# A change to a kernel

A Trainium2 kernel in raw Bass. Each change is traced through the code before it is run; then its result is given, and at the end why.

## The inputs

From the reference program:

~~~python
kernel_name = 'mk_lm_tower_d2_tok_ids2048_r4_48239a'
~~~

The reference program's inputs, by name, type and shape:

~~~text
x: int32 [8, 256]
L0_tok_Wq: float32 [4, 512, 128]
L0_tok_Wk: float32 [4, 512, 128]
L0_attn_Wr: float32 [2048, 512]
L0_attn_Wk: float32 [2048, 512]
L0_attn_Wv: float32 [2048, 512]
L0_attn_Wo: float32 [512, 2048]
L0_attn_time_decay: float32 [16, 128]
L0_attn_time_first: float32 [16, 128]
L0_attn_time_mix_k: float32 [1, 1, 512]
L0_attn_time_mix_v: float32 [1, 1, 512]
L0_attn_time_mix_r: float32 [1, 1, 512]
L0_ffn_w1: float32 [2048, 512]
L0_ffn_b1: float32 [2048]
L0_ffn_w2: float32 [512, 2048]
L0_ffn_b2: float32 [512]
L1_attn_Wq: float32 [512, 2048]
L1_attn_Wk: float32 [512, 2048]
L1_attn_Wv: float32 [512, 2048]
L1_attn_Wo: float32 [2048, 512]
L1_ffn_lut: float32 [16]
L1_ffn_gate_idx: int32 [1376, 512]
L1_ffn_up_idx: int32 [1376, 512]
L1_ffn_down_idx: int32 [512, 1376]
~~~

## The kernel

This version passes the check below. Parts that the changes do not touch are left out, as marked.

~~~python
from contextlib import ExitStack
import concourse.bass as bass
from concourse import mybir
ALU = mybir.AluOpType
ACT = mybir.ActivationFunctionType
AX = mybir.AxisListType
F32 = mybir.dt.float32
F16 = mybir.dt.float16
BF16 = mybir.dt.bfloat16
I32 = mybir.dt.int32
I16 = mybir.dt.int16
P = 128
B, S, D = 8, 256, 512
KT = D // P
NTOK = B * S
NT = NTOK // P
CH = 512
NC = NTOK // CH
TPC = CH // P
LAYERS = 4
HEADS = 16
FF = 2048
GLU = 1376
PW = 2048
# ... lines 25 to 27 left out
R_GROUPS = HEADS // RG
F_GROUPS = FF // (4 * P)
# ... lines 30 to 35 left out
WORK = 7430
DEC = 256
# ... lines 38 to 41 left out
RW_PIECES = 2 * R_GROUPS
RW_UNITS = NC * R_GROUPS
RW_SLOT = [(0, 3, 1, 2)[q % 4] for q in range(RW_UNITS - R_GROUPS)] + [(0, 3, 2)[q % 3] for q in range(R_GROUPS)]
P_RW = LAYERS // 2
# ... lines 46 to 50 left out
K_ID, K_MASK, K_IOTA, K_ROW, K_PET, K_PE = 0, 128, 256, 260, 772, 1796
N_CONST = K_PE + 2 * D
PASSES = ((0, 0), (0, 1), (1, 0))
def build(nc, a):
    with ExitStack() as ctx:
        def sb(name, shape, dt):
            return ctx.enter_context(nc.sbuf_tensor(name, shape, dt))
        def sem(name):
            return ctx.enter_context(nc.semaphore(name))
        h = sb("h", [P, NT, D], F32)
        planes = sb("planes", [P, 6, KT * NTOK], F16)
# ... lines 62 to 69 stand in the diff
        lutx = sb("lutx", [P, 8], I32)
        stat = sb("stat", [P, TPC, 6], F32)
        mv = sb("mv", [P, NT, 2], F32)
        rstd = sb("rstd", [P, NT], F32)
        half = sb("half", [P, TPC], F32)
        wsum = sb("wsum", [P, 8], F32)
# ... lines 76 to 79 left out
        work = sb("work", [P, WORK], F32)
        ps = ctx.enter_context(nc.psum_tensor("ps", [P, 8, 512], F32))
        dec_dram = a["glu_dec"]
        rw16 = nc.dram_tensor("rw16", (P, RW_PIECES, 2 * PW), F16, kind="Internal").ap()
        def w32(at, n):
            return work[:, at:at + n]
        def w16(at, n):
            return work[:, at:at + n // 2].bitcast(F16)
        def act_T(plane):
            return planes[:, plane, :].rearrange("p (k t) -> p k t", k=KT)
        tokT = [act_T(0), act_T(1)]
# ... lines 91 to 97 stand in the diff
        pT = [w16(1792 + i * 384, 768) for i in range(2)]
        b2row = planes[:, 4, :].bitcast(F32).rearrange("p (k t) -> p k t", k=KT)[:, 0:2, (NC - 1) * CH // 2:NC * CH // 2]
        tok_tmp = [w32(2560 + i * 512, 512) for i in range(4)]
        stg_full = [sem(f"stg_full{i}") for i in range(2)]
        consts_in, rest_in, b2_in = (sem(x) for x in (
            "consts_in", "rest_in", "b2_in"))
        w_ready = sem("w_ready")
        setup_done, abs_done, wsum_ps, scale_done, b2_added = (sem(x) for x in (
# ... lines 106 to 121 stand in the diff
            "mix_tmp", "mix_y", "mix_hi", "mix_lo"))
        r_ps, k2_ps, v_ps = (sem(x) for x in (
            "r_ps", "k2_ps", "v_ps"))
        r_sb, k_sb, kv_sb, scan_done, s_sb, o32_sb, o_hi, o_lo = (sem(x) for x in (
            "r_sb", "k_sb", "kv_sb", "scan_done", "s_sb", "o32_sb", "o_hi", "o_lo"))
        rw_hi, rw_lo, rw_out, rw_acc = (sem(x) for x in (
            "rw_hi", "rw_lo", "rw_out", "rw_acc"))
        rw_stored = [sem(f"rw_stored{i}") for i in range(2)]
# ... lines 130 to 146 left out
        te, ve, se, ge = nc.tensor, nc.vector, nc.scalar, nc.gpsimd
# ... lines 148 to 158 left out
        def pe_project(u, bank, done, w, x, between=None):
            for kt in range(KT):
                if kt == 1 and between is not None:
                    between()
                for n, (i, j) in enumerate(PASSES):
                    mm = te.matmul(ps[:, bank, :], w(i, kt), x(j, kt), start=(kt == 0 and n == 0),
                                   stop=(kt == KT - 1 and n == 2))
            mm.then_inc(done, 1)
        def pe_scores(pe, u):
            pe.wait_ge(q_split, u + 1)
            pe.wait_ge(k_split, u + 1)
            for b in range(2):
                t0 = b * S
# ... lines 172 to 182 stand in the diff
            for b in range(2):
                for i in range(3):
                    at = b * 384 + i * P
                    mm = te.transpose(ps[:, 4 + b, i * P:i * P + P], prob[:, at:at + P], ident[:, :])
            mm.then_inc(pT_ps, 1)
        def act_q(act, u):
            act.wait_ge(q_ps, u + 1)
            se.activation(qs[0], ps[:, 0, :], ACT.Copy, scale=SCALE).then_inc(q_hi, 1)
        def act_k(act, u):
            act.wait_ge(k_ps, u + 1)
            se.activation(ks[0], ps[:, 1, :], ACT.Copy).then_inc(k_hi, 1)
        def dve_q(dve, u):
            dve.wait_ge(q_hi, u + 1)
            ve.scalar_tensor_tensor(qs[1], ps[:, 0, :], SCALE, qs[0], ALU.mult, ALU.subtract).then_inc(q_split, 1)
        def dve_k(dve, u):
            dve.wait_ge(k_hi, u + 1)
# ... lines 199 to 204 stand in the diff
            act.wait_ge(row_max, u + 1)
            for b in range(2):
                se.activation(prob[:, b * 384:b * 384 + P], ps[:, 2, b * P:b * P + P], ACT.Exp,
                              bias=nmax[:, b:b + 1], accum_out=rsum[:, b:b + 1])
                last = se.activation(prob[:, b * 384 + P:b * 384 + 384], ps[:, 3, b * S:b * S + S], ACT.Exp,
                                     bias=nmax[:, 2 + b:3 + b], accum_out=rsum[:, 2 + b:3 + b])
            last.then_inc(exps, 1)
        def dve_norm(dve, u):
            dve.wait_ge(exps, u + 1)
            ve.reciprocal(rinv[:, :], rsum[:, :]).then_inc(inv_sum, 1)
            dve.wait_ge(inv_sum, u + 1)
            for b in range(2):
                x = prob[:, b * 384:b * 384 + P]
                ve.tensor_scalar(x, x, rinv[:, b:b + 1], None, ALU.mult)
                x = prob[:, b * 384 + P:b * 384 + 384]
                last = ve.tensor_scalar(x, x, rinv[:, 2 + b:3 + b], None, ALU.mult)
            last.then_inc(probs, 1)
        pT_view = ps[:, 4:6, 0:384]
        def act_pT(act, u):
            act.wait_ge(pT_ps, u + 1)
            se.activation(pT[0].rearrange("p (b k) -> p b k", b=2), pT_view, ACT.Copy).then_inc(pT_hi, 1)
        def dve_pT(dve, u):
# ... lines 227 to 282 stand in the diff
            if 4 <= e < 48:
                return ps[:, 3 if e < 44 else 6, :]
            return ps[:, (6 if e < 4 else 4) + e % 2, :]
        def middle(plane, kt):
            at = kt * NTOK + CH
            return planes[:, plane, at:at + 2 * CH].bitcast(F32)
        def ln_dve_chunk(dve, f, c, chain):
            for j in range(TPC):
                ins = ve.bn_stats(stat[:, j, :], h[:, c * TPC + j, :])
# ... lines 292 to 330 left out
        def ln_chunk(eng, part, f, c):
            for j in range(TPC):
                part(eng, f, c, j)
        def last_pair(eng, p, pairs):
            return eng.If(p > pairs - 2)
        def first_pair(eng, p):
            return eng.If(p < 1)
# ... lines 338 to 348 left out
        def x_buf(c):
            at = w32(3584, 4 * 514) if c == 0 else stg_flat[:, 0:4 * 514]
            return at.rearrange("p (k b t) -> p k b t", k=KT, b=2)
# ... lines 352 to 606 left out
        def split(pool, k, before, dst, nth, n=PW):
# ... lines 608 to 617 left out
        FF_LAG, FF_BUF = 4, 6
# ... lines 619 to 747 left out
        MU = LAYERS * NC
        vT = [[planes[:, 4, (q * 2 + i) * 2048:(q * 2 + i) * 2048 + 2048].rearrange("p (t d) -> p t d", t=TPC) for i in range(2)] for q in range(2)]
        oH = [[[planes[:, 5, ((q * 4 + j) * 2 + i) * 512:((q * 4 + j) * 2 + i) * 512 + 512] for i in range(2)] for j in range(4)] for q in range(2)]
        VB, OB, FB = 7, 6, 7
        def mo_u(p, s, j):
            return p * 32 + MU + 4 * s + j
        def mo_q(pe, p, s, j, which, between=None):
# ... lines 755 to 782 left out
        TAIL_BANK = [FB, 0, 1, 2]
# ... lines 784 to 857 left out
        def mo_dve_acc(dve, p, s, tt, bank=FB):
# ... lines 859 to 956 left out
        def mix_dve(dve, c, kt):
            def lo(x):
                dve.wait_ge(mix_hi, x + 1)
                ve.tensor_tensor(mix_dst(x, 1), mix_out(x), mix_dst(x, 0), ALU.subtract).then_inc(mix_lo, 1)
# ... lines 961 to 967 left out
            for w in range(3):
# ... lines 969 to 971 left out
                col = (C_MR, C_MK, C_MV)[w] + kt
                ve.scalar_tensor_tensor(mix_out(e).rearrange("p (b t) -> p b t", b=2), mix_t(c, q % 2),
                                        par[:, col:col + 1], x[:, kt, :, 0:256], ALU.mult, ALU.add).then_inc(mix_y, 1)
                if w > 0:
                    lo(e - 1)
            lo(e)
        def mix_act(act, c, kt):
# ... lines 979 to 1082 stand in the diff
                    if s < 7:
                        nxt(eng, p, s + 1)
                    else:
# ... lines 1086 to 1111 stand in the diff
            sp.dma_start(tok_cols[:, CH:NTOK], a["tok_cols"][:, CH:NTOK]).then_inc(rest_in, 16)
            for i in range(1, LAYERS):
                if i >= 2:
                    sp.wait_ge(w_ready, i - 1)
                sp.dma_start(stg[:, i % 2, 0:1024], a["tok_w"][i]).then_inc(stg_full[i % 2], 16)
            def load_rw32(j):
                sp.dma_start(stg[:, 0, :], a["rw_w"][j]).then_inc(stg_full[0], 16)
            def load_ff(i):
                sp.dma_start(stg[:, i % 2, :], a["ff_w"][i]).then_inc(stg_full[i % 2], 16)
            def load_abs(i):
                sp.dma_start(stg[:, 1, :], a["ff_w"][i]).then_inc(stg_full[1], 16)
            sp.wait_ge(w_ready, LAYERS - 1)
# ... lines 1124 to 1148 stand in the diff
                g = q % R_GROUPS
                if RW_SLOT[q] < 2:
                    at = 8192 if RW_SLOT[q] == 0 else 0
                    dst = wa[:, at:at + 8192].rearrange("p (a n) -> p a n", a=2)
                    src = rw16[:, 2 * g:2 * g + 2, :]
                else:
                    x = 2 * RW_SLOT[q] - 2
                    dst = planes[:, x:x + 2, :].rearrange("p a (k t) -> p (a k) t", k=KT)[:, :, CH:3 * CH]
# ... lines 1157 to 1162 stand in the diff
                sp.wait_ge(dec_chain, i * DEC_OPS + 3 + 1)
                if i < DEC_BLOCKS - 1:
# ... lines 1165 to 1205 left out
            for i in range(6):
# ... lines 1207 to 1211 left out
                sp.wait_ge(w_ready, WR_GL + i - 1)
                sp.dma_start(stg[:, i % 2, 0:n], dec_dram[:, at:at + n]).then_inc(stg_full[i % 2], 16)
# ... lines 1214 to 1217 left out
            sp.wait_ge(out_sem, 16 * NC)
        @block.gpsimd
# ... lines 1220 to 1236 stand in the diff
            def slot_free(slot):
                last = max(q for q in range(RW_UNITS) if RW_SLOT[q] == slot)
                pool.wait_ge(rw_out, RG * (last + 1))
# ... lines 1240 to 1274 left out
            gl_w(1)
            for b in range(GDEC_BLOCKS):
# ... lines 1277 to 1292 stand in the diff
            rw_act_all(act)
            ff_act_all(act)
            act.wait_ge(g_lo, NF)
            act_q(act, MU)
            act_k(act, MU)
# ... lines 1298 to 1309 left out
        def _(dve):
            k = [0]
            def chain(ins):
# ... lines 1313 to 1319 stand in the diff
            ve.memset(wsc[:, :], 0.0).then_inc(rw_stored[1], 16)
            ve.memset(rsum[:, :], 0.0).then_inc(dec_out, 16)
            ve.memset(stat[:, :, :], 0.0).then_inc(dec_chain, 1)
# ... lines 1323 to 1371 stand in the diff
            for b in range(2):
                for x in (kv_buf, s_buf):
                    ins = ve.memset(x[:, b, 0:1], 0.0)
# ... lines 1375 to 1422 left out
                    gdec_step(t, 4 + j)
            for j in range(TPC):
# ... lines 1425 to 1436 stand in the diff
            ff_pe(pe)
            pe.wait_ge(ff_acc, TPC * NC)
            mo_v(pe, 0, 0, 0)
            pe_scores(pe, MU)
# ... lines 1441 to 1488 left out
    parts, at = [], 0
# ... lines 1490 to 1505 left out
    consts = np.concatenate([
        np.eye(P, dtype=f), np.where(i[None, :] > i[:, None], f(-1e30), f(0)),
        (i[:, None] + P * np.arange(KT)[None, :]).astype(f),
        np.broadcast_to(np.arange(D, dtype=f), (P, D)), flat(rows(enc.T, S)), flat(rows(enc, D))], axis=1)
# ... lines 1510 to 1522 left out
~~~

## The check

Each version is built for the chip and then run in the instruction-level simulator with its race detector on. The run must end, and the outputs must be finite and agree with the reference within bounds. A version can fail by a data race, a semaphore race, a deadlock, NaN or inf, wrong values, a read of memory that it has not written, or a refusal by the build. The simulator fills memory that was never written with NaN and refuses most reads of bytes that still belong to an earlier tile.

## Change 1, to the kernel above

~~~diff
--- before.py
+++ after.py
@@ -62,8 +62,7 @@
         wa = sb("wa", [P, 16384], F16)
         stg = sb("stg", [P, 2, PW], F32)
         ident = sb("ident", [P, P], F32)
-        identb = sb("identb", [P, P], BF16)
-        maskb = sb("maskb", [P, P], BF16)
+        causal = sb("causal", [P, P], F32)
         par = sb("par", [P, N_PAR], F32)
         wdec = sb("wdec", [P, HEADS], F32)
         wtmp = sb("wtmp", [P, HEADS], F32)
@@ -91,7 +90,7 @@
         def encR(half_, tt):
             at = (tt % TPC) * NTOK + (tt // TPC) * CH
             return planes[:, 2 + half_, at:at + D]
-        setup32 = planes[:, 4:6, :].rearrange("p a b -> p (a b)").bitcast(F32)
+        h_flat = h.rearrange("p t d -> p (t d)")
         qs = [w16(i * 256, CH) for i in range(2)]
         ks = [w16(512 + i * 256, CH) for i in range(2)]
         prob = w32(1024, 768)
@@ -106,16 +105,20 @@
             "setup_done", "abs_done", "wsum_ps", "scale_done", "b2_added"))
         dve_chain, act_chain, pool_chain, dec_chain = (sem(x) for x in (
             "dve_chain", "act_chain", "pool_chain", "dec_chain"))
-        enc32, enc_hi, enc_lo, enc_lo_rows = (sem(x) for x in (
-            "enc32", "enc_hi", "enc_lo", "enc_lo_rows"))
+        enc32, enc_hi, enc_lo, row32, row_hi, row_lo = (sem(x) for x in (
+            "enc32", "enc_hi", "enc_lo", "row32", "row_hi", "row_lo"))
+        ew_ps, ew_hi, ew_lo, p1_hi, p1_lo = (sem(x) for x in (
+            "ew_ps", "ew_hi", "ew_lo", "p1_hi", "p1_lo"))
+        pt_ps, pt_hi, pt_lo, pr_ps, pr_hi, pr_lo = (sem(x) for x in (
+            "pt_ps", "pt_hi", "pt_lo", "pr_ps", "pr_hi", "pr_lo"))
         q_ps, k_ps, q_hi, k_hi, q_split, k_split = (sem(x) for x in (
             "q_ps", "k_ps", "q_hi", "k_hi", "q_split", "k_split"))
-        scored, row_max, exps, inv_sum, probs = (sem(x) for x in (
-            "scored", "row_max", "exps", "inv_sum", "probs"))
+        scored, masked, row_max, exps, inv_sum, probs = (sem(x) for x in (
+            "scored", "masked", "row_max", "exps", "inv_sum", "probs"))
         pT_ps, pT_hi, pT_split = (sem(x) for x in (
             "pT_ps", "pT_hi", "pT_split"))
-        to_ps, to_hi, to_free = (sem(x) for x in (
-            "to_ps", "to_hi", "to_free"))
+        to_ps, to_free = (sem(x) for x in (
+            "to_ps", "to_free"))
         ln_stat, ln_rstd, ln_x_ready, ln_T, ln_hi, ln_done = (sem(x) for x in (
             "ln_stat", "ln_rstd", "ln_x_ready", "ln_T", "ln_hi", "ln_done"))
         mix_tmp, mix_y, mix_hi, mix_lo = (sem(x) for x in (
@@ -172,11 +175,9 @@
                 first = ps[:, 2, b * P:b * P + P]
                 second = ps[:, 3, b * S:b * S + S]
                 for n, (i, j) in enumerate(PASSES):
-                    te.matmul(first, qs[i][:, t0:t0 + P], ks[j][:, t0:t0 + P], start=(n == 0), stop=False)
-                te.matmul(first, identb[:, :], maskb[:, :], start=False, stop=True)
+                    te.matmul(first, qs[i][:, t0:t0 + P], ks[j][:, t0:t0 + P], start=(n == 0), stop=(n == 2))
                 for n, (i, j) in enumerate(PASSES):
-                    te.matmul(second, qs[i][:, t0 + P:t0 + S], ks[j][:, t0:t0 + S], start=(n == 0), stop=False)
-                mm = te.matmul(second[:, P:S], identb[:, :], maskb[:, :], start=False, stop=True)
+                    mm = te.matmul(second, qs[i][:, t0 + P:t0 + S], ks[j][:, t0:t0 + S], start=(n == 0), stop=(n == 2))
             mm.then_inc(scored, 1)
         def pe_transpose_probs(pe, u):
             pe.wait_ge(probs, u + 1)
@@ -199,6 +200,11 @@
             ve.tensor_tensor(ks[1], ps[:, 1, :], ks[0], ALU.subtract).then_inc(k_split, 1)
         def dve_max(dve, u):
             dve.wait_ge(scored, u + 1)
+            mask = causal.rearrange("p (b k) -> p b k", b=1).to_broadcast([P, 2, P])
+            for x in (ps[:, 2, 0:S].rearrange("p (b k) -> p b k", b=2), ps[:, 3, :].rearrange("p (b k) -> p b k", b=2)[:, :, P:S]):
+                ins = ve.tensor_tensor(x, x, mask, ALU.add)
+            ins.then_inc(masked, 1)
+            dve.wait_ge(masked, u + 1)
             ve.tensor_reduce(nmax[:, 0:2], ps[:, 2, 0:S].rearrange("p (b k) -> p b k", b=2), AX.X, ALU.max, negate=True)
             ve.tensor_reduce(nmax[:, 2:4], ps[:, 3, :].rearrange("p (b k) -> p b k", b=2), AX.X, ALU.max, negate=True).then_inc(row_max, 1)
         def act_exp(act, u):
@@ -227,56 +233,131 @@
             dve.wait_ge(pT_hi, u + 1)
             ve.tensor_tensor(pT[1].rearrange("p (b k) -> p b k", b=2), pT_view,
                              pT[0].rearrange("p (b k) -> p b k", b=2), ALU.subtract).then_inc(pT_split, 1)
-        def tok_project(pe, l, u, c, q, bank, done):
+        TOK = [(0, 0), (0, 1), (1, 0), (0, 2), (1, 1), (2, 0), (0, 3), (1, 2), (2, 1), (3, 0), (1, 3), (2, 2), (3, 1), (2, 3), (3, 2), (3, 3)]
+        def nth(l, c, layers):
+            return sum(x in layers for x, _ in TOK[:TOK.index((l, c)) + 1])
+        OUT_AT = [TOK.index((LAYERS - 1, c)) + 1 for c in range(NC)]
+        def outs_before(u):
+            return TPC * sum(x < u for x in OUT_AT)
+        LN_UNIT = OUT_AT[0] + 2
+        TOK_W = wa[:, 8192:16384].rearrange("p (i l q k d) -> p i l q k d", i=2, l=LAYERS, q=2, k=KT)
+        def chunk_rows(half_, c, which):
+            return act_T(4 + half_)[:, which:which + 3:2, c * CH:c * CH + 384]
+        def p_rows(half_, c, b):
+            return act_T(4 + half_)[:, 2 * b, c * CH:c * CH + 384]
+        def p_cols(half_, c, b):
+            return act_T(4 + half_)[:, 2 * b + 1, c * CH:c * CH + 384]
+        def ew_tile(l, half_, tt):
+            at = l % 2 * 8192 + tt * 512 + half_ * 256
+            return h16[:, at:at + 256]
+        def ew_pair(l, half_, c, b):
+            at = l % 2 * 8192 + (c * TPC + 2 * b) * 512
+            return h16[:, at:at + 1024].rearrange("p (t i d) -> p t i d", t=2, i=2)[:, :, half_, :]
+        h16 = h_flat.bitcast(F16)
+        def tok_project0(pe, u, c, q, bank, done):
             if q == 0:
-                pe.wait_ge(enc_lo, 4 * (c + 1))
-                if c == 0:
-                    pe.wait_ge(w_ready, l + 1)
-            base = 8192
-            def w(i, kt):
-                at = base + i * 4096 + q * 512 + kt * P
-                if isinstance(l, int):
-                    return wa[:, at + l * 1024:at + l * 1024 + P]
-                return wa[:, bass.ds(l * 1024 + at, P)]
-            pe_project(u, bank, done, w, lambda j, kt: tokT[j][:, kt, c * CH:c * CH + CH])
-        TOK_OUT = [("T", i) for i in range(KT)] + [("R", i) for i in (1, 0, 3, 2)]
-        TOK_BANK = [0, 1, 6, 7] * 2
-        def tok_out_mm(pe, u, c, last_layer):
+                pe.wait_ge(enc_lo, KT * (c + 1))
+                pe.wait_ge(w_ready, 1)
+            pe_project(u, bank, done, lambda i, kt: TOK_W[:, i, 0, q, kt, :], lambda j, kt: tokT[j][:, kt, c * CH:c * CH + CH])
+        def tok_project(pe, u):
+            l, c = TOK[u]
+            if u > OUT_AT[0]:
+                pe.wait_ge(to_free, outs_before(u - 1))
+            if l == 0:
+                tok_project0(pe, u, c, 0, 0, q_ps)
+                tok_project0(pe, u, c, 1, 1, k_ps)
+                return
+            if l == 1:
+                pe.wait_ge(pT_split, TOK.index((0, c)) + 1)
+            else:
+                pe.wait_ge(pt_lo, nth(l - 1, c, (1, 2, 3)))
+            pe.wait_ge(ew_lo, 2 * nth(l - 1, c, (0, 1, 2)))
+            for q, done in ((0, q_ps), (1, k_ps)):
+                for b in range(2):
+                    for n, (i, j) in enumerate(PASSES):
+                        te.matmul(ps[:, q, b * S:b * S + S], ew_tile(l, i, c * TPC + 2 * b)[:, q * P:q * P + P],
+                                  p_cols(j, c, b)[:, 0:S], start=(n == 0), stop=False)
+                    for n, (i, j) in enumerate(PASSES):
+                        mm = te.matmul(ps[:, q, b * S + P:b * S + S], ew_tile(l, i, c * TPC + 2 * b + 1)[:, q * P:q * P + P],
+                                       p_cols(j, c, b)[:, S:384], start=False, stop=(n == 2))
+                mm.then_inc(done, 1)
+        def tok_ew(pe, u, b):
+            l, c = TOK[u]
+            k = nth(l, c, (0, 1, 2)) - 1
+            if b == 0:
+                pe.wait_ge(enc_lo, KT * (c + 1))
+                pe.wait_ge(w_ready, l + 2)
+                if outs_before(u + 1) > 0:
+                    pe.wait_ge(to_free, outs_before(u + 1))
+                if u > LN_UNIT:
+                    pe.wait_ge(ln_done, TPC)
+                if u > 0 and nth(*TOK[u - 1], (1, 2)) > 0:
+                    pe.wait_ge(pr_lo, nth(*TOK[u - 1], (1, 2)))
+            if k > 0:
+                pe.wait_ge(ew_lo, 2 * k - 1 + b)
+            for z in range(2):
+                tt = c * TPC + 2 * b + z
+                for kt in range(KT):
+                    for n, (i, j) in enumerate(PASSES):
+                        mm = te.matmul(ps[:, 6 + b, z * S:z * S + S].rearrange("p (q d) -> p q d", q=2),
+                                       tokT[j][:, kt, tt * P:tt * P + P], TOK_W[:, i, l + 1, :, kt, :],
+                                       start=(kt == 0 and n == 0), stop=(kt == KT - 1 and n == 2))
+            mm.then_inc(ew_ps, 1)
+        def tok_pt(pe, u):
+            l, c = TOK[u]
             pe.wait_ge(pT_split, u + 1)
-            pe.wait_ge(enc_lo_rows, 4 * (c + 1))
-            outs = TOK_OUT[4:] if last_layer else TOK_OUT
-            for n, (kind, i) in enumerate(outs):
-                bank = TOK_BANK[n]
-                pe.wait_ge(to_free, (96 + 4 * c + n + 1) if last_layer else u * 8 + n + 1)
-                if kind == "T":
-                    for b in range(2):
-                        k0 = c * TPC + 2 * b
-                        for m, (x, y) in enumerate(PASSES):
-                            te.matmul(ps[:, bank, b * S:b * S + S], encR(x, k0)[:, i * P:i * P + P],
-                                      pT[y][:, b * 384:b * 384 + S], start=(m == 0), stop=False)
-                        for m, (x, y) in enumerate(PASSES):
-                            mm = te.matmul(ps[:, bank, b * S + P:b * S + S], encR(x, k0 + 1)[:, i * P:i * P + P],
-                                           pT[y][:, b * 384 + S:b * 384 + 384], start=False, stop=(m == 2))
-                else:
-                    b, late = i // 2, i % 2
-                    k0 = c * TPC + 2 * b
-                    terms = [(k0, P if late else 0)] + ([(k0 + 1, S)] if late else [])
-                    for z, (kk, at) in enumerate(terms):
-                        for m, (x, y) in enumerate(PASSES):
-                            mm = te.matmul(ps[:, bank, :], pT[y][:, b * 384 + at:b * 384 + at + P], encR(x, kk),
-                                           start=(z == 0 and m == 0), stop=(z == len(terms) - 1 and m == 2))
+            if l == 1:
+                pe.wait_ge(p1_lo, nth(0, c, (0,)))
+            else:
+                pe.wait_ge(pr_lo, nth(l - 1, c, (1, 2)))
+            for b in range(2):
+                at, t0 = ps[:, 4 + b, :], b * 384
+                for n, (x, y) in enumerate(PASSES):
+                    te.matmul(at[:, 0:S], p_rows(x, c, b)[:, 0:P], pT[y][:, t0:t0 + S], start=(n == 0), stop=False)
+                for n, (x, y) in enumerate(PASSES):
+                    te.matmul(at[:, P:S], p_rows(x, c, b)[:, P:S], pT[y][:, t0 + S:t0 + 384], start=False, stop=(n == 2))
+                for n, (x, y) in enumerate(PASSES):
+                    mm = te.matmul(at[:, S:384], p_rows(x, c, b)[:, S:384], pT[y][:, t0 + S:t0 + 384], start=(n == 0), stop=(n == 2))
+            mm.then_inc(pt_ps, 1)
+        def tok_pr(pe, u):
+            l, c = TOK[u]
+            for b in range(2):
+                pe.wait_ge(ew_lo, 2 * nth(l, c, (0, 1, 2)) - 1 + b)
+                at, t0 = ps[:, 6 + b, :], b * 384
+                for n, (x, y) in enumerate(PASSES):
+                    te.matmul(at[:, P:384], pT[y][:, t0 + S:t0 + 384], p_rows(x, c, b)[:, P:384], start=(n == 0), stop=False)
+                for n, (x, y) in enumerate(PASSES):
+                    te.matmul(at[:, P:S], pT[y][:, t0 + P:t0 + S], p_rows(x, c, b)[:, 0:P], start=False, stop=(n == 2))
+                for n, (x, y) in enumerate(PASSES):
+                    mm = te.matmul(at[:, 0:P], pT[y][:, t0:t0 + P], p_rows(x, c, b)[:, 0:P], start=(n == 0), stop=(n == 2))
+            mm.then_inc(pr_ps, 1)
+        TOK_OUT = [1, 3, 0, 2]
+        def tok_out(pe, c):
+            u = OUT_AT[c]
+            if c == 0:
+                pe.wait_ge(row_lo, NT)
+            if c > 1:
+                pe.wait_ge(ln_done, TPC)
+            pe.wait_ge(ew_lo, 2 * nth(*TOK[u - 1], (0, 1, 2)))
+            pe.wait_ge(pr_lo, nth(*TOK[u - 1], (1, 2)))
+            pe.wait_ge(pt_lo, nth(LAYERS - 1, c, (1, 2, 3)))
+            for n, i in enumerate(TOK_OUT):
+                b, late = i // 2, i % 2
+                if TPC * c + n >= 2:
+                    pe.wait_ge(to_free, TPC * c + n - 1)
+                k0 = c * TPC + 2 * b
+                terms = [(k0, P if late else 0)] + ([(k0 + 1, S)] if late else [])
+                for z, (kk, at) in enumerate(terms):
+                    for m, (x, y) in enumerate(PASSES):
+                        mm = te.matmul(ps[:, 6 + n % 2, :], p_cols(y, c, b)[:, at:at + P], encR(x, kk),
+                                       start=(z == 0 and m == 0), stop=(z == len(terms) - 1 and m == 2))
                 mm.then_inc(to_ps, 1)
-        def tok_dst(c, n, half_):
-            kind, i = TOK_OUT[n]
-            if kind == "T":
-                return tokT[half_][:, i, c * CH:c * CH + CH]
-            return encR(half_, c * TPC + i)
         def ln_x(e):
             if 4 <= e < 16:
                 return middle(*((0, 2), (0, 3), (1, 0), (1, 1))[e % 4]).rearrange("p (k t) -> p k t", k=2)
             if e < 32:
-                x = planes[:, 4 + e % 4 // 2, :].bitcast(F32).rearrange("p (k t) -> p k t", k=KT)
-                at = ((NC - 1) * CH if e < 16 else 0) // 2
+                x = planes[:, (0 if e < 4 else 4) + e % 4 // 2, :].bitcast(F32).rearrange("p (k t) -> p k t", k=KT)
+                at = (CH if e < 4 else 0) // 2
                 return x[:, 2 * (e % 2):2 * (e % 2) + 2, at:at + CH // 2]
             return w32(5382 + e % 4 * 512, 512).rearrange("p (k t) -> p k t", k=2)
         def ln_bank(e):
@@ -979,104 +1060,181 @@
             for e in range(12 * c + 3 * kt, 12 * c + 3 * kt + 3):
                 act.wait_ge(mix_y, e + 1)
                 se.activation(mix_dst(e, 0), mix_out(e), ACT.Copy).then_inc(mix_hi, 1)
-        MIX_AT = [(), (0,), (1,), (2, 3)]
-        def rw_split_act(act, l, c):
-            k, half_ = c % 2, wa[:, c % 2 * 2 * PW:c % 2 * 2 * PW + PW]
-            act.wait_ge(stg_full[0], l * 64 + 16 * (P_RW + c + 1))
-            act.wait_ge(rw_stored[k], l * 32 + 16 * (c // 2 + 1))
-            se.activation(half_, stg[:, 0, :], ACT.Copy).then_inc(rw_hi, 1)
+        def rw_split_act(act, j):
+            act.wait_ge(stg_full[0], 16 * (P_RW + j + 1))
+            act.wait_ge(rw_stored[j % 2], 16 * (j // 2 + 1))
+            se.activation(wa[:, j % 2 * 2 * PW:j % 2 * 2 * PW + PW], stg[:, 0, :], ACT.Copy).then_inc(rw_hi, 1)
         def rw_split_pool(pool, j):
             pool.wait_ge(rw_hi, j + 1)
             at = j % 2 * 2 * PW
             for x in range(0, PW, CH):
                 ins = ge.tensor_tensor(wa[:, at + PW + x:at + PW + x + CH], stg[:, 0, x:x + CH], wa[:, at + x:at + x + CH], ALU.subtract)
             ins.then_inc(rw_lo, 1)
-        def tok_pe(pe, l, c, nxt):
-            u = l * 4 + c
-            if nxt is not None:
-                pe.wait_ge(to_free, 96 + 4 * c + 2 if isinstance(l, int) else u * 8 + 2)
-                tok_project(pe, nxt[0], u + 1, nxt[1], 0, 0, q_ps)
-                tok_project(pe, nxt[0], u + 1, nxt[1], 1, 1, k_ps)
-            pe_transpose_probs(pe, u)
-            if isinstance(l, int) and c == 1:
-                ln_chunk(pe, ln_pe, 0, 0)
-            if nxt is not None:
-                pe_scores(pe, u + 1)
-            if isinstance(l, int) and c == 1:
-                pe.wait_ge(ln_done, 4)
-            tok_out_mm(pe, u, c, isinstance(l, int) and l == LAYERS - 1)
-        def tok_act(act, l, c, nxt):
-            u = l * 4 + c
-            last = isinstance(l, int) and l == LAYERS - 1
-            if nxt is not None:
-                act_q(act, u + 1)
-                act_k(act, u + 1)
-            act_pT(act, u)
-            if last and c == 1:
-                ln_chunk(act, mix_act_copy, 0, 0)
-            def out(n):
-                act.wait_ge(to_ps, u * 8 + n + 1)
-                se.activation(tok_dst(c, n, 0), ps[:, TOK_BANK[n], :], ACT.Copy).then_inc(to_hi, 1)
-            if not last:
-                out(0), out(1)
-            if nxt is not None:
-                act_exp(act, u + 1)
-            if not last:
-                for n in range(2, 8):
-                    out(n)
+        COLS_AT = {0: 2, 3: 3}
+        ROWS_AT = {4: (0, 1, 2), 5: (3, 4, 5), 6: (6, 7, 8), 7: (9, 10, 11), 8: (12, 13), 9: (14, 15)}
+        MIX_AT = {LN_UNIT + kt: kt for kt in range(KT)}
+        assert LN_UNIT + KT == LAYERS * NC
+        def tok_pe(pe):
+            tok_project0(pe, 0, 0, 0, 0, q_ps)
+            tok_project0(pe, 0, 0, 1, 1, k_ps)
+            pe_scores(pe, 0)
+            for u, (l, c) in enumerate(TOK):
+                if u < MU - 1:
+                    tok_project(pe, u + 1)
+                if u in OUT_AT:
+                    tok_out(pe, OUT_AT.index(u))
+                if l < LAYERS - 1:
+                    tok_ew(pe, u, 0)
+                if u > 0:
+                    if TOK[u - 1][0] > 0:
+                        pe.wait_ge(pt_lo, nth(*TOK[u - 1], (1, 2, 3)))
+                    else:
+                        pe.wait_ge(pT_split, u)
+                pe_transpose_probs(pe, u)
+                if u == LN_UNIT:
+                    pe.wait_ge(pr_lo, nth(*TOK[u - 1], (1, 2)))
+                    pe.wait_ge(ew_lo, 2 * nth(*TOK[u - 1], (0, 1, 2)))
+                    ln_chunk(pe, ln_pe, 0, 0)
+                if u < MU - 1:
+                    pe_scores(pe, u + 1)
+                if l < LAYERS - 1:
+                    tok_ew(pe, u, 1)
+                if l > 0:
+                    tok_pt(pe, u)
+                if l in (1, 2):
+                    tok_pr(pe, u)
+            tok_out(pe, NC - 1)
+        def tok_act_out(act, c):
+            for n, i in enumerate(TOK_OUT):
+                act.wait_ge(to_ps, TPC * c + n + 1)
+                se.activation(h[:, c * TPC + i, :], ps[:, 6 + n % 2, :], ACT.Copy).then_inc(to_free, 1)
+        def tok_act_ew(act, u, b):
+            l, c = TOK[u]
+            act.wait_ge(ew_ps, 2 * nth(l, c, (0, 1, 2)) - 1 + b)
+            se.activation(ew_pair(l + 1, 0, c, b), ps[:, 6 + b, :].rearrange("p (t d) -> p t d", t=2), ACT.Copy).then_inc(ew_hi, 1)
+        def cols_act(act, c):
+            for n in range(KT * c, KT * c + KT):
+                act.wait_ge(enc32, n + 1)
+                se.activation(tokT[0][:, n % KT, c * CH:c * CH + CH], tok_tmp[n % 4], ACT.Copy).then_inc(enc_hi, 1)
+        def tok_act(act):
+            cols_act(act, 0), cols_act(act, 1)
+            act_q(act, 0)
+            act_k(act, 0)
+            act_exp(act, 0)
+            for u, (l, c) in enumerate(TOK):
+                if u < MU - 1:
+                    act_q(act, u + 1)
+                    act_k(act, u + 1)
+                if u in OUT_AT:
+                    tok_act_out(act, OUT_AT.index(u))
+                if l < LAYERS - 1:
+                    tok_act_ew(act, u, 0)
+                if l == 0:
+                    act.wait_ge(probs, u + 1)
+                    se.activation(chunk_rows(0, c, 0), prob.rearrange("p (b k) -> p b k", b=2), ACT.Copy).then_inc(p1_hi, 1)
+                    act.wait_ge(pT_ps, u + 1)
+                    se.activation(chunk_rows(0, c, 1), pT_view, ACT.Copy).then_inc(pT_hi, 1)
+                    act.wait_ge(p1_lo, nth(0, c, (0,)))
+                else:
+                    act_pT(act, u)
+                if u == LN_UNIT:
+                    ln_chunk(act, mix_act_copy, 0, 0)
+                if u < MU - 1:
+                    act_exp(act, u + 1)
+                if l < LAYERS - 1:
+                    tok_act_ew(act, u, 1)
+                if l > 0:
+                    act.wait_ge(pt_ps, nth(l, c, (1, 2, 3)))
+                    se.activation(chunk_rows(0, c, 1), pT_view, ACT.Copy).then_inc(pt_hi, 1)
+                if l in (1, 2):
+                    act.wait_ge(pr_ps, nth(l, c, (1, 2)))
+                    se.activation(chunk_rows(0, c, 0), ps[:, 6:8, 0:384], ACT.Copy).then_inc(pr_hi, 1)
+                if u in COLS_AT:
+                    cols_act(act, COLS_AT[u])
+                for r in ROWS_AT.get(u, ()):
+                    act.wait_ge(row32, r + 1)
+                    se.activation(encR(0, r), tok_tmp[r % 4], ACT.Copy).then_inc(row_hi, 1)
+                if u in MIX_AT:
+                    mix_act(act, 0, MIX_AT[u])
+                rw_split_act(act, u)
+                if u % 2 == 0:
+                    k = u // 2
+                    act.wait_ge(stg_full[1], 16 * (LAYERS // 2 + k + 1))
+                    col = k % 2 * 4 + k // 2
+                    se.activation(stg[:, 1, :], stg[:, 1, :], ACT.Abs, accum_out=wsum[:, col:col + 1]).then_inc(abs_done, 1)
+            tok_act_out(act, NC - 1)
+        def tok_dve_ew(dve, u, b):
+            l, c = TOK[u]
+            dve.wait_ge(ew_hi, 2 * nth(l, c, (0, 1, 2)) - 1 + b)
+            ve.tensor_tensor(ew_pair(l + 1, 1, c, b), ps[:, 6 + b, :].rearrange("p (t d) -> p t d", t=2),
+                             ew_pair(l + 1, 0, c, b), ALU.subtract).then_inc(ew_lo, 1)
+        def cols_dve(dve, c):
+            def lo(n):
+                dve.wait_ge(enc_hi, n + 1)
+                ve.tensor_tensor(tokT[1][:, n % KT, c * CH:c * CH + CH], tok_tmp[n % 4], tokT[0][:, n % KT, c * CH:c * CH + CH],
+                                 ALU.subtract).then_inc(enc_lo, 1)
+            for n in range(KT * c, KT * c + KT):
+                if n >= 4:
+                    dve.wait_ge(enc_lo, n - 3)
+                kt = n % KT
+                ve.scalar_tensor_tensor(tok_tmp[n % 4].rearrange("p (b t) -> p b t", b=2),
+                                        tok_cols[:, c * CH:c * CH + CH].rearrange("p (b t) -> p b t", b=2), iota[:, kt:kt + 1],
+                                        peT[:, kt:kt + 1, :].to_broadcast([P, 2, S]), ALU.is_equal, ALU.add).then_inc(enc32, 1)
+                if kt > 0:
+                    lo(n - 1)
+            lo(KT * c + KT - 1)
+        def rows_dve(dve, r):
+            if r < 4:
+                dve.wait_ge(enc_lo, NT - 3 + r)
             else:
-                for n in range(4):
-                    i = TOK_OUT[4 + n][1]
-                    act.wait_ge(to_ps, 96 + 4 * c + n + 1)
-                    se.activation(h[:, c * TPC + i, :], ps[:, TOK_BANK[n], :], ACT.Copy).then_inc(to_free, 1)
-            if last:
-                for kt in MIX_AT[c]:
-                    mix_act(act, 0, kt)
-            rw_split_act(act, l, c)
-            if c < 2:
-                act.wait_ge(stg_full[1], l * 32 + 16 * (LAYERS // 2 + c + 1))
-                se.activation(stg[:, 1, :], stg[:, 1, :], ACT.Abs, accum_out=wabs(l, c)).then_inc(abs_done, 1)
-        def wabs(l, k):
-            return wsum[:, k * 4 + l:k * 4 + l + 1] if isinstance(l, int) else wsum[:, bass.ds(l + k * 4, 1)]
-        def tok_dve(dve, l, c, nxt, chain):
-            u = l * 4 + c
-            last = isinstance(l, int) and l == LAYERS - 1
-            if nxt is not None:
-                dve_q(dve, u + 1)
-                dve_k(dve, u + 1)
-            if last and c == 1:
-                ln_chunk(dve, ln_dve_x, 0, 0)
-            dve_pT(dve, u)
-            if nxt is not None:
-                dve_max(dve, u + 1)
-            def out(n):
-                dve.wait_ge(to_hi, u * 8 + n + 1)
-                ve.tensor_tensor(tok_dst(c, n, 1), ps[:, TOK_BANK[n], :], tok_dst(c, n, 0), ALU.subtract).then_inc(to_free, 1)
-            if not last:
-                for n in range(4):
-                    out(n)
-            if nxt is not None:
-                dve_norm(dve, u + 1)
-            if not last:
-                for n in range(4, 8):
-                    out(n)
-            else:
-                for kt in MIX_AT[c]:
-                    mix_dve(dve, 0, kt)
-                if c == 0:
-                    dve.wait_ge(to_free, 4 + 96 + 4)
+                dve.wait_ge(row_lo, r - 3)
+            ve.scalar_tensor_tensor(tok_tmp[r % 4], row, tok_rows[:, r:r + 1], pe_rows[:, r % 2, :], ALU.is_equal, ALU.add).then_inc(row32, 1)
+        def tok_dve(dve, chain, setup):
+            cols_dve(dve, 0)
+            setup()
+            cols_dve(dve, 1)
+            dve_q(dve, 0)
+            dve_k(dve, 0)
+            dve_max(dve, 0)
+            dve_norm(dve, 0)
+            for u, (l, c) in enumerate(TOK):
+                if u < MU - 1:
+                    dve_q(dve, u + 1)
+                    dve_k(dve, u + 1)
+                if l < LAYERS - 1:
+                    tok_dve_ew(dve, u, 0)
+                if l == 0:
+                    dve.wait_ge(p1_hi, nth(0, c, (0,)))
+                    ve.tensor_tensor(chunk_rows(1, c, 0), prob.rearrange("p (b k) -> p b k", b=2), chunk_rows(0, c, 0),
+                                     ALU.subtract).then_inc(p1_lo, 1)
+                    dve.wait_ge(pT_hi, u + 1)
+                    ve.tensor_tensor(chunk_rows(1, c, 1), pT_view, chunk_rows(0, c, 1), ALU.subtract).then_inc(pT_split, 1)
+                else:
+                    dve_pT(dve, u)
+                if u < MU - 1:
+                    dve_max(dve, u + 1)
+                    dve_norm(dve, u + 1)
+                if l < LAYERS - 1:
+                    tok_dve_ew(dve, u, 1)
+                if l > 0:
+                    dve.wait_ge(pt_hi, nth(l, c, (1, 2, 3)))
+                    ve.tensor_tensor(chunk_rows(1, c, 1), pT_view, chunk_rows(0, c, 1), ALU.subtract).then_inc(pt_lo, 1)
+                if l in (1, 2):
+                    dve.wait_ge(pr_hi, nth(l, c, (1, 2)))
+                    ve.tensor_tensor(chunk_rows(1, c, 0), ps[:, 6:8, 0:384], chunk_rows(0, c, 0), ALU.subtract).then_inc(pr_lo, 1)
+                if u in COLS_AT:
+                    cols_dve(dve, COLS_AT[u])
+                for r in ROWS_AT.get(u, ()):
+                    rows_dve(dve, r)
+                if u == OUT_AT[0]:
+                    dve.wait_ge(to_free, TPC)
                     ln_dve_chunk(dve, 0, 0, chain)
-        def tower(eng, body, encode=None, before_last=None):
-            with eng.Fori(0, LAYERS - 1) as l:
-                for c in range(NC):
-                    body(eng, l, c, (l, c + 1) if c < NC - 1 else (l + 1, 0))
-                    if c < 2 and encode is not None:
-                        with first_pair(eng, l):
-                            encode(NC - 1, c)
-            if before_last is not None:
-                before_last()
-            for c in range(NC):
-                body(eng, LAYERS - 1, c, (LAYERS - 1, c + 1) if c < NC - 1 else None)
+                if u == OUT_AT[0] + 1:
+                    dve.wait_ge(row_lo, NT)
+                    ve.memset(x_buf(0)[:, :, :, 0:1], 0.0).then_inc(setup_done, 1)
+                    ln_chunk(dve, ln_dve_x, 0, 0)
+                if u in MIX_AT:
+                    mix_dve(dve, 0, MIX_AT[u])
         def steps8(eng, pairs, own, nxt):
             with eng.Fori(0, pairs) as p:
                 for s in range(8):
@@ -1086,26 +1244,24 @@
                         with eng.If(p < pairs - 1):
                             nxt(eng, p + 1, 0)
                     own(eng, p, s)
-        row = setup32[:, 0:D]
-        peT = setup32[:, D:D + KT * S].rearrange("p (k t) -> p k t", k=KT)
-        pe_rows = setup32[:, D + KT * S:D + KT * S + 2 * D].rearrange("p (a d) -> p a d", a=2)
-        tok_cols = setup32[:, 2560:2560 + NTOK].bitcast(I32)
-        tok_rows_i = setup32[:, 4608:4624].bitcast(I32)
-        tok_rows = setup32[:, 4624:4640]
+        peT = h_flat[:, 3072:4096].rearrange("p (k t) -> p k t", k=KT)
+        tok_cols = h_flat[:, 1024:3072].bitcast(I32)
+        row = w32(4608, D)
+        tok_rows_i = work[:, 5120:5136].bitcast(I32)
+        tok_rows = work[:, 5136:5152]
+        pe_rows = w32(6144, 2 * D).rearrange("p (a d) -> p a d", a=2)
         ones = w32(7200, P)
         mask32 = work[:, 6000:6132]
         iota = work[:, 6128:6132]
-        def enc_dst(e, half_):
-            c, n = e // 8, e % 8
-            return tokT[half_][:, n, c * CH:c * CH + CH] if n < 4 else encR(half_, c * TPC + n - 4)
         block = ctx.enter_context(nc.Block())
         @block.sync
         def _(sp):
             sp.dma_start(mask32, a["consts"][:, P:P + 132]).then_inc(consts_in, 16)
-            sp.dma_start(setup32[:, 0:1536], a["consts"][:, K_ROW:K_ROW + 1536]).then_inc(consts_in, 16)
+            sp.dma_start(peT.rearrange("p k t -> p (k t)"), a["consts"][:, K_PET:K_PET + KT * S]).then_inc(consts_in, 16)
             sp.dma_start(tok_cols[:, 0:CH], a["tok_cols"][:, 0:CH]).then_inc(consts_in, 16)
             sp.dma_start(stg[:, 0, 0:1024], a["tok_w"][0]).then_inc(stg_full[0], 16)
-            sp.dma_start(setup32[:, 1536:2560], a["consts"][:, K_ROW + 1536:K_ROW + 2560]).then_inc(rest_in, 16)
+            sp.dma_start(row, a["consts"][:, K_ROW:K_ROW + D]).then_inc(rest_in, 16)
+            sp.dma_start(pe_rows.rearrange("p a d -> p (a d)"), a["consts"][:, K_PE:K_PE + 2 * D]).then_inc(rest_in, 16)
             sp.dma_start(tok_rows_i, a["tok_rows"]).then_inc(rest_in, 16)
             sp.dma_start(ident[:, :], a["consts"][:, 0:P]).then_inc(rest_in, 16)
             sp.dma_start(par[:, :], a["par"]).then_inc(rest_in, 16)
@@ -1124,25 +1280,28 @@
             load_rw32(0)
             sp.wait_ge(w_ready, LAYERS)
             load_abs(0)
-            for j in range(RW_PIECES):
+            def store_rw(j):
                 sp.wait_ge(rw_lo, j + 1)
                 sp.dma_start(rw16[:, j, :], wa[:, j % 2 * 2 * PW:(j % 2 + 1) * 2 * PW]).then_inc(rw_stored[j % 2], 16)
-                if j < RW_PIECES - 1:
-                    load_rw32(j + 1)
-                if j % 4 < 2 and j // 4 * 2 + j % 4 < 2 * F_GROUPS - 1:
-                    i = j // 4 * 2 + j % 4
-                    sp.wait_ge(abs_done, i + 1)
-                    load_abs(i + 1)
+            for j in range(RW_PIECES - 1):
+                store_rw(j)
+                load_rw32(j + 1)
+                if j % 2 == 0 and j // 2 < 2 * F_GROUPS - 1:
+                    sp.wait_ge(abs_done, j // 2 + 1)
+                    load_abs(j // 2 + 1)
             def load_rw(q):
                 if q < 2:
-                    sp.wait_ge(k_ps, MU)
+                    if q == 0:
+                        sp.wait_ge(ew_ps, 2 * (MU - NC))
+                    else:
+                        sp.wait_ge(to_ps, 3 * TPC)
                     sp.wait_ge(rw_stored[0], 16 + 16 * (q + 1))
                     sp.wait_ge(rw_stored[1], 16 + 16 * (q + 1))
                 elif q == 2:
                     for k in range(2):
                         sp.wait_ge(rw_stored[k], 16 + 16 * (RW_PIECES // 2))
                 elif q == 3:
-                    sp.wait_ge(to_free, 4 + 96 + 16)
+                    sp.wait_ge(to_ps, NT)
                 else:
                     before = max(x for x in range(q) if RW_SLOT[x] == RW_SLOT[q])
                     sp.wait_ge(rw_out, RG * (before + 1))
@@ -1157,6 +1316,7 @@
                     src = rw16[:, 2 * g:2 * g + 2, :].rearrange("p a (k t) -> p (a k) t", k=KT)
                 sp.dma_start(dst, src).then_inc(rw_in[RW_SLOT[q]], 16)
             load_rw(0), load_rw(1)
+            store_rw(RW_PIECES - 1)
             def load_idx(i):
                 sp.dma_start(dec_idx, a["glu_idx"][:, i * DEC:i * DEC + DEC]).then_inc(idx_in, 16)
             def store_dec(i):
@@ -1220,17 +1380,15 @@
         def _(pool):
             def tok_split(i):
                 split(pool, i % 2, i // 2, [wa[:, 8192 + x * 4096 + i * 1024:8192 + x * 4096 + i * 1024 + 1024] for x in range(2)], i, 1024)
-            def enc_low_rows(c):
-                for n in range(TPC):
-                    e = 8 * c + 4 + n
-                    pool.wait_ge(enc_hi, e + 1)
-                    ge.tensor_tensor(enc_dst(e, 1), tok_tmp[e % 4], enc_dst(e, 0), ALU.subtract).then_inc(enc_lo_rows, 1)
-            tok_split(0), enc_low_rows(0), enc_low_rows(1), tok_split(1), tok_split(2)
-            enc_low_rows(2), tok_split(3), rw_split_pool(pool, 0), enc_low_rows(3)
-            for j in range(1, RW_PIECES):
-                if j == RW_PIECES - NC:
+            for i in range(LAYERS):
+                tok_split(i)
+            for u in range(MU):
+                for r in ROWS_AT.get(u, ()):
+                    pool.wait_ge(row_hi, r + 1)
+                    ge.tensor_tensor(encR(1, r), tok_tmp[r % 4], encR(0, r), ALU.subtract).then_inc(row_lo, 1)
+                if u == OUT_AT[0]:
                     ln_pool_chunk(pool, 0, 0)
-                rw_split_pool(pool, j)
+                rw_split_pool(pool, u)
             def ffn_piece(g, k):
                 dst = weight_slot("ffn", g)[:, k * PW:k * PW + PW]
                 ternary(pool, k, P_FF[k] + g, k, dst, 2 * g + k)
@@ -1277,16 +1435,7 @@
                 gdec_pool_split(pool, b)
         @block.scalar
         def _(act):
-            def encode(c, part):
-                for e in range(8 * c + 4 * part, 8 * c + 4 * part + 4):
-                    act.wait_ge(enc32, e + 1)
-                    se.activation(enc_dst(e, 0), tok_tmp[e % 4], ACT.Copy).then_inc(enc_hi, 1)
-            encode(0, 0), encode(0, 1), encode(1, 0), encode(1, 1)
-            act_q(act, 0)
-            act_k(act, 0)
-            encode(2, 0), encode(2, 1)
-            act_exp(act, 0)
-            tower(act, tok_act, encode)
+            tok_act(act)
             se.activation(wtmp[:, :], par[:, C_DECAY:C_DECAY + HEADS], ACT.Exp).then_inc(act_chain, 1)
             act.wait_ge(act_chain, 1)
             se.activation(wdec[:, :], wtmp[:, :], ACT.Exp, scale=-1.0).then_inc(act_chain, 1)
@@ -1313,7 +1462,7 @@
                 k[0] += 1
                 ins.then_inc(dve_chain, 1)
                 dve.wait_ge(dve_chain, k[0])
-            ve.memset(ones, 1.0).then_inc(to_free, 4)
+            ve.memset(ones, 1.0)
             ve.memset(wsum[:, :], 0.0).then_inc(wo_ps, 4)
             ve.memset(half[:, :], -0.5).then_inc(wo_acc, 2)
             ve.memset(nmax[:, :], 0.0).then_inc(rw_stored[0], 16)
@@ -1323,49 +1472,18 @@
             ve.memset(mv[:, :, :], 0.0).then_inc(mw_ps, 8)
             ve.memset(rstd[:, :], 0.0).then_inc(mw_acc, 8)
             def setup():
-                dve.wait_ge(rest_in, 80)
+                dve.wait_ge(rest_in, 96)
                 lut = par[:, C_LUT:C_LUT + 16].bitcast(I32).rearrange("p (j b) -> p j b", b=2)
                 ve.tensor_tensor(lutx[:, :], lut[:, :, 0], lut[:, :, 1], ALU.bitwise_xor)
-                ve.tensor_copy(identb[:, :], ident[:, :])
-                ve.tensor_copy(maskb[:, :], mask32[:, 0:P])
+                ve.tensor_copy(causal[:, :], mask32[:, 0:P])
                 chain(ve.tensor_copy(tok_rows, tok_rows_i))
-            def enc_low(e):
-                dve.wait_ge(enc_hi, e + 1)
-                ve.tensor_tensor(enc_dst(e, 1), tok_tmp[e % 4], enc_dst(e, 0), ALU.subtract).then_inc(enc_lo, 1)
-            def encode(c, part):
-                for e in range(8 * c + 4 * part, 8 * c + 4 * part + 4):
-                    n = e % 8
-                    if e == 4:
-                        setup()
-                    if e >= 4:
-                        dve.wait_ge(enc_lo if n >= 4 else enc_lo_rows, (e - 4) // 8 * 4 + (e - 4) % 4 + 1)
-                    if n < 4:
-                        for b in range(2):
-                            ins = ve.scalar_tensor_tensor(tok_tmp[e % 4][:, b * S:b * S + S], tok_cols[:, c * CH + b * S:c * CH + b * S + S],
-                                                          iota[:, n:n + 1], peT[:, n, :], ALU.is_equal, ALU.add)
-                    else:
-                        tt = c * TPC + n - 4
-                        ins = ve.scalar_tensor_tensor(tok_tmp[e % 4], row, tok_rows[:, tt:tt + 1], pe_rows[:, tt % 2, :],
-                                                      ALU.is_equal, ALU.add)
-                    ins.then_inc(enc32, 1)
-                    if 0 < n < 4:
-                        enc_low(e - 1)
-                if part == 0:
-                    enc_low(8 * c + 3)
             dve.wait_ge(consts_in, 48)
-            encode(0, 0), encode(0, 1), encode(1, 0), encode(1, 1)
-            dve_q(dve, 0)
-            dve_k(dve, 0)
-            encode(2, 0), encode(2, 1)
-            dve_max(dve, 0)
-            dve_norm(dve, 0)
-            tower(dve, lambda *x: tok_dve(*x, chain), encode,
-                  lambda: ve.memset(x_buf(0)[:, :, :, 0:1], 0.0).then_inc(setup_done, 1))
+            tok_dve(dve, chain, setup)
             dve.wait_ge(wsum_ps, 1)
             chain(ve.tensor_reduce(wsc[:, 0:2], ps[:, 7, 0:8].rearrange("p (w g) -> p w g", w=2), AX.X, ALU.add))
             chain(ve.tensor_scalar(wsc[:, 2:4], wsc[:, 0:2], 1.0 / (FF * D), 1e-8, ALU.mult, ALU.max))
             ve.reciprocal(wsc[:, 4:6], wsc[:, 2:4]).then_inc(scale_done, 1)
-            dve.wait_ge(to_free, 4 + 96 + 16)
+            dve.wait_ge(to_free, NT)
             dve.wait_ge(rw_lo, RW_PIECES)
             dve.wait_ge(abs_done, 2 * F_GROUPS)
             ve.memset(x_buf(1)[:, :, :, 0:1], 0.0).then_inc(setup_done, 1)
@@ -1425,12 +1543,9 @@
                 accumulate(dve, O_GL + 44 + j, 6 + j % 2, 12 + j)
         @block.tensor
         def _(pe):
-            tok_project(pe, 0, 0, 0, 0, 0, q_ps)
-            tok_project(pe, 0, 0, 0, 1, 1, k_ps)
-            pe_scores(pe, 0)
-            tower(pe, tok_pe)
+            tok_pe(pe)
             pe.wait_ge(abs_done, 2 * F_GROUPS)
-            pe.wait_ge(to_free, 4 + 96 + 16)
+            pe.wait_ge(to_free, NT)
             te.matmul(ps[:, 7, 0:8], ones, wsum[:, :], start=True, stop=True).then_inc(wsum_ps, 1)
             pe.wait_ge(scale_done, 1)
             rw_pe(pe)
~~~

### Trace

1. Hunks in order.
 - `identb`/`maskb` become `causal` F32 (256+256 bytes become 512). `setup32` gives way to `h_flat`, and about 13 net semaphores are added.
 - `pe_scores` loses the mask matmuls. `dve_max` adds the mask in PSUM banks 2 and 3 and uses `masked`.
 - The token tower is rewritten around `TOK`, a cumulative attention matrix in planes 4 and 5, and weight products in `h16`. Banks are 0/1 for q,k, 2/3 for scores, 4/5 for pT and pt, and 6/7 for ew, pr, out and LN.
 - `ln_x(e<4)` moves to planes 0/1.
 - The ACT, DVE, Pool and PE bodies are unrolled over 16 units.
 - Setup constants move to `h` and `work`. SP store and load waits change, `rest_in` goes to 96, and the `ones` memset loses its increment.

2. Tables. The index of (l,c) in TOK is: (0,c) = 0,1,3,6; (1,c) = 2,4,7,10; (2,c) = 5,8,11,13; (3,c) = 9,12,14,15. So OUT_AT = [10,13,15,16] and LN_UNIT = 12. MIX_AT covers 12..15, and the assert 12+4 = 16 holds. ROWS_AT covers 3+3+3+3+2+2 = 16 rows.

3. Mask. `causal` is copied in setup before `chain(...)`, which waits for a later DVE op. The add has one PSUM input, one SBUF input and an F32 PSUM output, which is legal; the Trainium skill's PSUM page allows one PSUM tensor input and 4-byte writes. Columns 0:128 and 128:256 of bank 2 and 128:256 of each half of bank 3 are the diagonal blocks. The reduce waits `masked`, u+1. Exp waits `row_max`. The shape `[P,2,P]` matches.

4. Setup bytes. DMAs on `rest_in` are row, pe_rows, tok_rows_i, ident, par and the tail of tok_cols: 6×16 = 96. `consts_in` has three: 48. `cols_dve(0)` reads only iota, peT and the first 512 tok_cols, all under 48. In `work`: tok_tmp 2560..4608, row 4608..5120, tok_rows to 5152, mask 6000..6132, pe_rows 6144..7168, ones 7200..7328. These are disjoint.

5. Does `h16` overwrite tok_cols or peT too soon? ew for layer 1 goes to F32 4096..8192. ew(2,c=0) at u=2 writes 0..1024, below tok_cols at 1024. ew(2,1) at u=4 writes 1024..2048. ACT reaches it after `cols_act(3)`, whose `enc32` 16 follows the last DVE read. ew(2,3) at u=10 covers peT, also later. This is safe.

6. Do outputs overwrite live ew?
 - out(0) at u=10 writes h 0..2048: ew(2,0) and ew(2,1), last read by projects 5 and 8.
 - out(1) at u=13 writes 2048..4096. ew(2,3) is read by project 13, issued in iteration 12.
 - out(2) at u=15 writes 4096..6144, ew(3,0) and ew(3,1). out(3) comes after project 15.
 Each follows a PE `to_ps` issued after those reads.

7. Cumulative product. Columns of pT are A00ᵀ, A10ᵀ, A11ᵀ. `tok_pr` forms A11·[P10,P11] + A10·P00 and A00·P00. `tok_pt` forms P00ᵀ[A00ᵀ,A10ᵀ] + P10ᵀA11ᵀ in P:S, then P11ᵀA11ᵀ. The late `start` clears bits, not the data of a finished group, as the Trainium skill's PSUM page states. Project uses EWᵀ·P columns with the k1 tile added only to the second queries. The algebra agrees with the old layer-by-layer form.

8. Banks 4/5. The transpose of u waits `pt_lo` of unit u-1, or `pT_split` u when that unit has l=0. `tok_pt` waits `pT_split` u+1. pT is rewritten by `act_pT(u+1)` only after `pT_ps`, which PE issues after pr(u). prob is rewritten by exp(u+1) after ACT has waited both `pT_ps` and `p1_lo`.

9. Banks 6/7. ew(u,0) waits `pr_lo` of the previous unit and `to_free`. With k earlier pairs, it waits `ew_lo` 2k-1, which is the previous b=0; b=1 waits 2k. pr waits `ew_lo` per bank. out g≥2 waits `to_free` g-1: g=4 needs 3, the third evacuation, bank 6. Correct.

10. Suspicion: LN transposes fill banks 6/7 at u=12, yet `tok_out(1)` at u=13 has no `ln_done` wait, because `if c > 1`. It does wait `pt_lo` nth(3,1), which includes unit 12. DVE gives that after `pt_hi` of unit 12, and ACT issues that copy after `ln_chunk(act, mix_act_copy, 0, 0)` in its FIFO. The LN bank reads are thus ordered before it. ew at u=13 waits `ln_done` as well.

11. Deadlock, first trip. PE: project 1, ew(0,0), transpose 0, scores 1, ew(0,1). ACT: q1, k1, ew0, p1_hi, pT_hi, `p1_lo`, exp1, ew1, cols 2. DVE: q1, k1, ew0, p1_lo, pT_split, max1, norm1, ew1, cols 2. Every wait is supplied by an earlier item.
 Middle, u=10: out(0) needs `row_lo` 16. The last rows come at u=9; Pool row 14 comes behind `rw_split_pool(8)` and needs `row_hi` 15, which ACT gives at u=9. Then ACT gives `to_free` 4, DVE makes statistics, and Pool runs its LN part before split 10. The LN bodies are left out.
 Last: tok_out(3) waits `pt_lo` 12, `ew_lo` 24, `pr_lo` 8; all counts are exact.

12. tok_tmp reuse. Column n waits `enc_lo` n-3; row r<4 waits 13+r; later rows wait `row_lo` r-3. Row 7 at u=6 waits 4, given by Pool at u=5. x_buf(0) at 3584..5640 overlaps tok_tmp and row, and `dve.wait_ge(row_lo, NT)` precedes its memset.

13. `ln_x(e<4)` is chunk 1 of planes 0/1. Its last reader is ew(2,1) at u=8, and DVE has waited `ew_hi` for it. e=4 overlaps e=1 through `middle`, but is written after the mixes, which run after the copies of chunk 0.

14. SP. load_rw(0) fills wa 8192.. after `ew_ps` 24, the last weight read. load_rw(1) fills chunks 1,2 of planes 4/5 after `to_ps` 12, when out(2) has read chunk 2. q=3 fills planes 2/3 after `to_ps` 16. Can two stores mix on one `rw_stored`? ACT waits for store j-2 before producing j, so only one is in flight. store_rw(15) comes after load_rw(1), whose waits do not need it. Abs: loads 1..7 at j=0..12, eight reads at even u, columns as before.

15. `ones` has no increment of its own. The next DVE memset increments, and PE later waits many DVE semaphores, so FIFO completion covers it. Any use of removed names in the left-out lines cannot be seen.

16. Weighing: no printed line gives a fault. The riskiest access is out(1) into the LN banks, closed by `pe.wait_ge(pt_lo, nth(LAYERS - 1, c, (1, 2, 3)))`. The forecast is a pass, with residual risk in the unseen LN and mix addresses.

Verdict before the run: it passes the check (chance of passing: 83 in 100).

### Result

The version passed the check.

## Why change 1 passed

A near version produced NaN or inf:

~~~text
NonfiniteError: planes has 319 nan elements, 1.947021484375%
~~~

From that version to this one:

~~~diff
--- before.py
+++ after.py
@@ -358,5 +358,5 @@
             if e < 32:
                 x = planes[:, (0 if e < 4 else 4) + e % 4 // 2, :].bitcast(F32).rearrange("p (k t) -> p k t", k=KT)
-                at = ((NC - 1) * CH if e < 16 else 0) // 2
+                at = (CH if e < 4 else 0) // 2
                 return x[:, 2 * (e % 2):2 * (e % 2) + 2, at:at + CH // 2]
             return w32(5382 + e % 4 * 512, 512).rearrange("p (k t) -> p k t", k=2)
~~~

The easiest place to break is scratch reuse. At `u == OUT_AT[0] + 1`, unit 11, DVE runs `ln_chunk(dve, ln_dve_x, 0, 0)`, and for `e < 4` `ln_x` now lies in planes 0/1, where `tokT` lives. `at = (CH if e < 4 else 0) // 2` gives F32 256..512, F16 columns 512..1024: chunk 1. Its last reader is `tok_ew` of (2,1), unit 8, and DVE has already waited on `ew_hi` for that pair. The rule, from the code: scratch may take only columns whose last reader has finished.

In the near version `(NC - 1) * CH // 2` is 768, so F16 1536..2048: chunk 3. `tok_ew` at unit 13, (2,3), still reads `tokT[j][:, kt, tt * P:tt * P + P]` there and would take fp32 halves as F16. The message gives 319 nan elements as 1.947021484375%, so the read has 16384 elements, 128 × 128, exactly such a tile. That the reader is `tok_ew` of unit 13 is likely; the message does not name it. Elements `e` of 4 to 15 return earlier through `middle`, and 16 to 31 get 0 in both versions, so only `e < 4` differs.

The trace in hindsight. Step 13 decided it: it names chunk 1 of planes 0/1, the last reader at u=8, and the `ew_hi` wait. Step 2's table supplies the units, including (2,3) at 13, on which the near version's failure turns. The trace did not set chunk 3 beside chunk 1, and step 16 ranked out(1) into banks 6/7 as the riskiest access instead. Steps 10, 11 and 13 lean partly on left-out LN and mix bodies, and step 15 leaves removed names in unseen lines open. The pass settles these doubts for the simulator: no race or deadlock was reported there, and the build found every name. A chip run is not run.

To carry over. When a reordering change moves scratch into a live operand's plane, list for each chunk its last reader under the new order, and check that the writing engine has waited on that reader before it overwrites exactly those columns.
